# A change to a kernel

A Trainium2 kernel in Tile. Each change is traced through the code before it is run; then its result is given, and at the end why.

## The inputs

From the reference program:

~~~python
kernel_name = 'mk_xattn_ffn_d1_seqx_r4_a0ad05'
~~~

The reference program's inputs, by name, type and shape:

~~~text
x: float32 [4, 1024, 256]
ctx_1024: float32 [4, 77, 256]
L0_xattn_Wq: float32 [256, 256]
L0_xattn_Wkv: float32 [256, 512]
L0_xattn_Wout: float32 [256, 256]
L0_xattn_bout: float32 [256]
L0_ffn_w_fc: float32 [1024, 256]
L0_ffn_b_fc: float32 [1024]
L0_ffn_w_proj: float32 [256, 1024]
L0_ffn_b_proj: float32 [256]
~~~

## The kernel

This version passes the check below. Lines that stand in the diff are not repeated here, as marked.

~~~python
from collections import deque
from contextlib import ExitStack
import concourse.bass as bass
import concourse.tile as tile
from concourse import mybir
from concourse._compat import with_exitstack
from concourse.masks import make_identity
F32 = mybir.dt.float32
BF16 = mybir.dt.bfloat16
I32 = mybir.dt.int32
AF = mybir.ActivationFunctionType
ALU = mybir.AluOpType
AX = mybir.AxisListType
PSUM = bass.MemoryType.PSUM
P = 128
HEADS = 16
HD = 16
PAD = 32
HPC = P // HD
MXR = 1
HPG = 4
NG = HEADS // HPG
ICW = 512
EPS = 1e-5
NEG = -1e30
QBLK = 32
MBITS = 3
def merge(*lists):
    items = []
    for n, units in enumerate(lists):
        for i, u in enumerate(units):
            items.append(((i + 0.5) / len(units), n, u))
    items.sort(key=lambda t: t[:2])
    return [u for _, _, u in items]
@with_exitstack
def kernel_body(
    ctx: ExitStack,
    tc: tile.TileContext,
    x: bass.AP,
    mem: bass.AP,
    wq: bass.AP,
    wkv: bass.AP,
    wout: bass.AP,
    bout: bass.AP,
    w_fc: bass.AP,
    b_fc: bass.AP,
    w_proj: bass.AP,
    b_proj: bass.AP,
    out: bass.AP,
):
    nc = tc.nc
    B, N, D = x.shape
    M = mem.shape[1]
    HID = w_fc.shape[0]
    NT = N // P
    TT = B * NT
    KC = D // P
    HC = HID // P
    scale = HD ** -0.5
    xf = x.flatten_outer_dims()
    of = out.flatten_outer_dims()
    const = ctx.enter_context(tc.tile_pool(name="const", bufs=1))
# ... lines 63 to 87 stand in the diff
    tri = const.tile([P, ICW], F32, name="tri")
    nc.gpsimd.memset(tri, 0.0)
    nc.gpsimd.affine_select(
        out=tri[:, ZW:], in_=tri[:, ZW:], compare_op=ALU.is_ge, fill=NEG, base=0,
        pattern=[[-1, P]], channel_multiplier=1,
    )
    ones3 = const.tile([3, P], BF16, name="ones3")
    nc.gpsimd.memset(ones3, 1.0)
    ident4 = ident.rearrange("p (c r) -> p c r", r=PAD)
    negrow = const.tile([P, 1], F32, name="negrow")
    nc.vector.tensor_reduce(negrow, ident4[:, :, MXR], axis=AX.X, op=ALU.add, negate=True)
    identb = const.tile([P, P], BF16, name="identb")
    nc.vector.tensor_copy(identb, ident)
    NBIAS = 2 * D + HID
    bias3 = const.tile([3, NBIAS], BF16, name="bias3")
    B_OUT, B_PROJ, B_FC = 0, D, 2 * D
    def bias_parts(tile_of, lo, srcs):
        n = sum(src.shape[0] for src in srcs)
        braw = tile_of(n)
        at = 0
        for src in srcs:
            nc.scalar.dma_start(
                out=braw[:, at : at + src.shape[0]], in_=src.partition_broadcast(3)
            )
            at += src.shape[0]
        bacc_ = tile_of(n)
        part = tile_of(n).bitcast(BF16)[:, 0:n]
        into = bias3[:, lo : lo + n]
        def emit():
            for r in range(3):
                nc.vector.tensor_copy(part, braw)
                if r == 0:
                    nc.vector.tensor_scalar(bacc_, part, ident[0:3, 0:1], None, ALU.mult)
                else:
                    nc.vector.scalar_tensor_tensor(
                        bacc_ if r < 2 else into, part, ident[0:3, r : r + 1], bacc_,
                        ALU.mult, ALU.add,
                    )
                if r < 2:
                    nc.vector.tensor_sub(braw, braw, part)
# ... lines 128 to 136 stand in the diff
        v = small.tile([P, n], F32, name="v")
        nc.vector.tensor_scalar(v, mv[:, t0:t1, 1], EPS, None, ALU.add)
        y = small.tile([P, n], F32, name="y")
        nc.vector.tensor_scalar(
            y.bitcast(I32), v.bitcast(I32), -0.5, float(0x5F3759DF), ALU.mult, ALU.add
        )
        e = small.tile([P, n], F32, name="e")
        for step in range(3):
            nc.vector.tensor_mul(e, y, y)
# ... lines 146 to 157 stand in the diff
        )
# ... lines 159 to 170 stand in the diff
    mv2 = const.tile([P, TT, 2], F32, name="mv2")
    rstd2 = const.tile([P, TT], F32, name="rstd2")
# ... lines 173 to 186 stand in the diff
        KEYS = M + N
        NJ = -(-KEYS // P)
        NIC = N // ICW
        VP, VOFF, SUMROW = 2 * HD + 3, (0, 3), (1, PAD - 1)
        vaugs = [keep.tile([P, NJ, HPC * VP], F32, name=f"vaug{i}") for i in range(2)]
# ... lines 192 to 199 stand in the diff
        for i in range(2):
            nc.gpsimd.memset(qTs[i], 0.0)
        for i in range(2):
            nc.scalar.copy(kTs[i], negrow.broadcast_to([P, KEYS]))
        def clear_units():
            units = [lambda: nc.gpsimd.memset(vaugs[0], 1.0)]
            for i in range(2, NQK):
                units.append(lambda i=i: nc.gpsimd.memset(qTs[i], 0.0))
                units.append(
                    lambda i=i: nc.gpsimd.tensor_copy(kTs[i], negrow.broadcast_to([P, KEYS]))
                )
            return units + [lambda: nc.gpsimd.memset(vaugs[1], 1.0)]
        junk = keep.tile([P, ICW], BF16, name="junk")
        def s_tile(shape, dtype=F32):
# ... lines 214 to 258 stand in the diff
                    nc.tensor.matmul(
                        vp[:nj, :], xT[b][:, k, jt * P : jt * P + nj], wv[:, k, :],
                        start=(k == 0), stop=(k == KC - 1),
                    )
                base = vaugs[b % 2][:nj, jt, :]
                nc.scalar.copy(
                    bass.AP(
                        base.tensor, base.offset,
                        [base.ap[0], [VP, HPC], [VOFF[1], 2], [2, HD]],
                    ),
                    vp[:nj, :].rearrange("p (q e d) -> p q e d", e=2, d=HD),
                )
            return emit
# ... lines 272 to 282 stand in the diff
                for k in range(KC):
                    nc.tensor.matmul(
                        pp[:, :n],
                        w[:, k, hi * P : (hi + 1) * P],
                        xT[b][:, k, first + lo : first + lo + n],
# ... lines 288 to 310 stand in the diff
            return [qk_unit(hh, "k", p) for p in range(-(-KEYS // ICW))]
        def q_units(hh):
            return [qk_unit(hh, "q", p) for p in range(NIC)] + [move_unit(hh, "q")]
        def max_pieces():
            pieces = []
            for it in range(NT):
                n = M + (it + 1) * P
                many = -(-n // ICW)
                step = -(-n // (2 * many)) * 2
                cuts = [min(i * step, n) for i in range(many + 1)]
                pieces += [(it, cuts[i], cuts[i + 1], i, many) for i in range(many)]
            return pieces
        mxs = {}
        def max_matmul(kk, piece, c, sp):
            it, lo, hi, _, _ = piece
            rows = slice(c * PAD, (c + 1) * PAD)
            nc.tensor.matmul(
                sp[:, 0 : hi - lo], qTs[kk % NQK][rows, it * P : (it + 1) * P],
                kTs[kk % NQK][rows, lo:hi],
                start=True, stop=True,
            )
        def max_reduce(kk, piece, c, sp):
            it, lo, hi, i, many = piece
            w = hi - lo
            if i == 0:
                before = -3.0e38
            else:
                before = mxs[kk, it, c][:, i - 1 : i]
            if i == many - 1:
                col = (it // 4 * HPG + c) * 4 + it % 4
                into = mxps[kk % 2][:, col : col + 1]
                mask = tri[:, ICW - w : ICW]
            else:
                if i == 0:
                    mxs[kk, it, c] = small.tile([P, 2], F32, name="mx", bufs=8)
                into = mxs[kk, it, c][:, i : i + 1]
                mask = tri[:, 0:w]
            if i == 0 and many > 1:
                nc.vector.tensor_reduce(into, sp[:, 0:w], axis=AX.X, op=ALU.max)
            else:
                nc.vector.tensor_tensor_reduce(
                    junk[:, 0:w], sp[:, 0:w], mask, 1.0, before, ALU.add, ALU.max, into
                )
        def put_max(kk, half):
            mt = small.tile([P, PAD], F32, name="mt")
            nc.vector.transpose(mt, mxps[kk % 2])
            NQ, NI = P // PAD, ICW // P
            md = dram.tile([NQ, 2, HPG, NI, PAD], F32, name="md")
            nc.sync.dma_start(out=md.rearrange("q f c i j -> (q f c i) j"), in_=mt)
            nc.sync.dma_start(
                out=qTs[kk % NQK][MXR:P:PAD, half * ICW : (half + 1) * ICW].rearrange(
                    "c (i q j) -> c i q j", q=NQ, j=PAD
                ),
                in_=md[:, half].rearrange("q c i j -> c i q j"),
            )
        def score_pieces():
            pieces = []
            for ic in range(NIC):
                for t in range(NJ):
                    i0 = max(0, t * P - M, ic * ICW)
                    if i0 < (ic + 1) * ICW:
                        pieces.append((t, ic, i0, (ic + 1) * ICW))
            return pieces
        PIECES = score_pieces()
        LAST = {ic: max(n for n, p in enumerate(PIECES) if p[1] == ic) for ic in range(NIC)}
        pts, av = {}, {}
        def score_matmul(kk, n, c, st, e):
            t, ic, i0, i1 = PIECES[n]
            nj = min(P, KEYS - t * P)
            rows = slice(c * PAD, (c + 1) * PAD)
            nc.tensor.matmul(
                st[:nj, e, : i1 - i0], kTs[kk % NQK][rows, t * P : t * P + nj],
                qTs[kk % NQK][rows, i0:i1],
                start=True, stop=True,
            )
        def score_exp(kk, n, pair, st):
            t, ic, i0, i1 = PIECES[n]
            nj = min(P, KEYS - t * P)
            w = i1 - i0
            pt = ptp.tile([P, 2, ICW], F32, name="pt")
            nc.scalar.activation(pt[:nj, :, :w], st[:nj, :, :w], AF.Exp, scale=scale)
            base = i0 - (t * P - M)
            behind = min(w, nj - 1 - base)
            if behind > 0:
                nc.gpsimd.affine_select(
                    out=pt[:nj, :, :behind], in_=pt[:nj, :, :behind], compare_op=ALU.is_ge,
                    fill=0.0, base=base, pattern=[[0, 2], [1, behind]], channel_multiplier=-1,
                )
            pts[kk, n, pair] = pt
        def times_v(kk, n, part):
            b, g = divmod(kk, NG)
            t, ic, i0, i1 = PIECES[n]
            nj = min(P, KEYS - t * P)
            w = i1 - i0
            cut = w // 4 * 2 if w >= ICW // 2 else w
            lo, hi = (0, cut) if part == 0 else (cut, w)
            if t == 0 and part == 0:
                av[kk, ic] = ps_av.tile([P, ICW], F32, name="av_ps")
            acc = av[kk, ic]
            off = i0 - ic * ICW
            if lo < hi:
                for c in range(HPG):
                    v0 = (g * HPG + c) // 2 * VP + VOFF[c % 2]
                    nc.tensor.matmul(
                        acc[c * PAD : (c + 1) * PAD, off + lo : off + hi],
                        vaugs[b % 2][:nj, t, v0 : v0 + PAD],
                        pts[kk, n, c // 2][:nj, c % 2, lo:hi],
                        start=(t == 0 and part == 0),
                        stop=(n == LAST[ic]),
                        skip_group_check=True,
# ... lines 421 to 436 stand in the diff
            for e in range(2):
                nc.sync.dma_start(
# ... lines 439 to 507 stand in the diff
        ]
        w_units += [
            weight_unit(
                w_proj[r * P : (r + 1) * P, q * D : (q + 1) * D],
                wprT[:, q * KC : (q + 1) * KC, r * P : (r + 1) * P],
            )
            for r in range(D // P) for q in range(HID // D)
        ]
        MAXP = max_pieces()
        assert len(MAXP) == len(PIECES)
        STEPS = len(PIECES)
        HALF_AT = max(n for n, p in enumerate(MAXP) if p[0] < ICW // P)
        LAG = 2
        late = deque()
        LATER = 3
        clock = [0]
        pending = []
        carry = []
# ... lines 526 to 533 stand in the diff
            pending[:] = [p for p in pending if p[0] > clock[0]]
            for _, stage in sorted(due, key=lambda p: p[0]):
                stage()
        def first_step(n):
            st = ps_st.tile([P, 2, ICW], F32, name="st_ps")
            tops = [s_tile([P, ICW]), s_tile([P, ICW]), st[:, 0, :], st[:, 1, :]]
            for c, sp in enumerate(tops):
                max_matmul(0, MAXP[n], c, sp)
            for c, sp in enumerate(tops):
                max_reduce(0, MAXP[n], c, sp)
        def half_step(kk, n, pair):
            other = 1 - pair
            tops, st = [], None
            has_max, has_main = kk + 1 < B * NG, kk >= 0
            if has_main:
                st = ps_st.tile([P, 2, ICW], F32, name="st_ps")
            for e in range(2):
                if has_max:
                    tops.append(s_tile([P, ICW]))
                    max_matmul(kk + 1, MAXP[n], pair * 2 + e, tops[e])
                if has_main:
                    score_matmul(kk, n, other * 2 + e, st, e)
            for e, sp in enumerate(tops):
                max_reduce(kk + 1, MAXP[n], pair * 2 + e, sp)
            if has_main:
                score_exp(kk, n, other, st)
        def run(kk, extras):
# ... lines 561 to 569 stand in the diff
                        half_step(kk, n, pair)
                    elif pair == 0:
                        first_step(n)
                    if len(late) > LAG - 1:
                        k2, n2 = late[0]
                        times_v(k2, n2, pair)
                        if pair:
                            late.popleft()
                    if n == 1 and pair == 0 and kk >= 0:
                        put_max(kk, 1)
# ... lines 580 to 592 stand in the diff
        last = B * NG - 1
        pairs = B * NG // 2
        def bias_tile(n):
            return ptp.tile([P, 2, ICW], F32, name="pt").rearrange("p e n -> p (e n)")[0:3, 0:n]
# ... lines 597 to 703 stand in the diff
]
_OUTS = [((4, 1024, 256), "float32")]
def kernel(**inputs):
    import numpy as _np
    import concourse.bacc as _bacc
    import concourse.tile as _tile
    from concourse import mybir as _mybir
    from concourse.bass_utils import run_bass_kernel_spmd as _run
    nc = _bacc.Bacc("TRN2", target_bir_lowering=False, num_devices=1)
    arrays, args = {}, []
    for name in _INS:
        a = _np.ascontiguousarray(inputs[name])
        arrays[f"in_{name}_dram"] = a
        args.append(nc.dram_tensor(f"in_{name}_dram", a.shape, _mybir.dt.from_np(a.dtype), kind="ExternalInput").ap())
    for i, (shape, dtype) in enumerate(_OUTS):
        dt = _mybir.dt.from_np(_np.dtype(dtype))
        args.append(nc.dram_tensor(f"out_{i}_dram", shape, dt, kind="ExternalOutput").ap())
    with _tile.TileContext(nc) as tc:
        kernel_body(tc, *args)
    r = _run(nc, [arrays], core_ids=[0])
    got = tuple(r.results[0][f"out_{i}_dram"] for i in range(len(_OUTS)))
    return got[0]
~~~

## The check

Each version is built for the chip and then run in the instruction-level simulator with its race detector on. The run must end, and the outputs must be finite and agree with the reference within bounds. A version can fail by a data race, a semaphore race, a deadlock, NaN or inf, wrong values, a read of memory that it has not written, or a refusal by the build. The simulator fills memory that was never written with NaN and refuses most reads of bytes that still belong to an earlier tile. Tile gives a tile its slot at its first write; tiles of one tag take their slots in the order in which the code first writes them, while other ready work may be reordered; a deadlock over slots is found when the kernel is built.

## Change 1, to the kernel above

~~~diff
--- before.py
+++ after.py
@@ -63,25 +63,12 @@
     small = ctx.enter_context(tc.tile_pool(name="small", bufs=4))
     mode = ExitStack()
     mode.enter_context(tc.manual_schedule())
-    x_all = const.tile([P, TT, D], F32, name="x_all")
-    def load_x(t0, n):
-        nc.sync.dma_start(
-            out=x_all[:, t0 : t0 + n, :],
-            in_=xf[t0 * P : (t0 + n) * P, :].rearrange("(t p) d -> p t d", p=P),
-        )
-    for t0 in range(0, NT, 2):
-        load_x(t0, 2)
-    ctx_sb = const.tile([M, B, D], F32, name="ctx_sb")
-    nc.scalar.dma_start(out=ctx_sb, in_=mem.rearrange("b m d -> m b d"))
     wq_sb = const.tile([P, KC, D], F32, name="wq_sb")
     wk_sb = const.tile([P, KC, D], F32, name="wk_sb")
     wv = const.tile([P, KC, D], F32, name="wv")
     wo_sb = const.tile([P, KC, D], F32, name="wo_sb")
     for w, src in ((wk_sb, wkv[:, 0:D]), (wq_sb, wq), (wv, wkv[:, D : 2 * D]), (wo_sb, wout)):
         nc.scalar.dma_start(out=w, in_=src.rearrange("(k p) n -> p k n", p=P))
-    for b in range(1, B):
-        for half in range(2):
-            load_x(b * NT + half * NT // 2, NT // 2)
     ident = const.tile([P, P], F32, name="ident")
     make_identity(nc, ident)
     ZW = ICW - P
@@ -128,9 +115,9 @@
         return emit
     wfcT = const.tile([P, KC, HID], BF16, name="wfcT")
     wprT = const.tile([P, HC, D], BF16, name="wprT")
-    def stats(t, mv):
+    def stats(src, mv, t):
         st = small.tile([P, 6], F32, name="st")
-        nc.vector.bn_stats(st, x_all[:, t, :])
+        nc.vector.bn_stats(st, src)
         nc.vector.bn_aggr(mv[:, t, :], st)
     def inv_std(mv, rstd, t0, t1):
         n = t1 - t0
@@ -146,12 +133,14 @@
             nc.vector.tensor_mul(e, e, v)
             nc.vector.tensor_scalar(e, e, -0.5, 1.5, ALU.mult, ALU.add)
             nc.vector.tensor_mul(y if step < 2 else rstd[:, t0:t1], y, e)
-    def block_quant(pool, src, n, dst):
+    def quant_steps(src, n, tag):
         nb = n // QBLK
-        src3 = src.rearrange("p (n k) -> p n k", k=QBLK)
-        amax = small.tile([P, nb], F32, name=f"amax{n}")
-        nc.vector.tensor_reduce(amax, src3, axis=AX.X, op=ALU.max, apply_absolute_value=True)
-        mag = small.tile([P, nb], F32, name=f"mag{n}")
+        amax = small.tile([P, nb], F32, name=f"amax{tag}")
+        nc.vector.tensor_reduce(
+            amax, src.rearrange("p (n k) -> p n k", k=QBLK), axis=AX.X, op=ALU.max,
+            apply_absolute_value=True,
+        )
+        mag = small.tile([P, nb], F32, name=f"mag{tag}")
         nc.vector.tensor_scalar(
             mag.bitcast(I32), amax.bitcast(I32), 0x7F800000, 0x00400000,
             ALU.bitwise_and, ALU.bitwise_or,
@@ -159,12 +148,14 @@
         nc.vector.tensor_scalar(
             mag, mag, 1.5 * 2.0 ** -126, 2.0 ** (23 - MBITS), ALU.max, ALU.mult
         )
-        magb = mag.unsqueeze(2).broadcast_to([P, nb, QBLK])
-        up = pool.tile([P, n], F32, name=f"up{n}")
-        up3 = up.rearrange("p (n k) -> p n k", k=QBLK)
-        nc.vector.tensor_tensor(up3, src3, magb, ALU.add)
+        return mag
+    def quant_round(src, mag, dst):
+        n = src.shape[-1]
+        magb = mag.unsqueeze(2).broadcast_to([P, n // QBLK, QBLK])
+        src3 = src.rearrange("p (n k) -> p n k", k=QBLK)
+        nc.vector.tensor_tensor(src3, src3, magb, ALU.add)
         nc.gpsimd.tensor_tensor(
-            dst.rearrange("p (n k) -> p n k", k=QBLK), up3, magb, ALU.subtract
+            dst.rearrange("p (n k) -> p n k", k=QBLK), src3, magb, ALU.subtract
         )
     mv1 = const.tile([P, TT, 2], F32, name="mv1")
     rstd1 = const.tile([P, TT], F32, name="rstd1")
@@ -173,14 +164,19 @@
     with ExitStack() as actx:
         ap = lambda name, bufs, **kw: actx.enter_context(tc.tile_pool(name=name, bufs=bufs, **kw))
         keep = ap("keep", 1)
-        xtp = ap("xtp", 2)
-        osp = ap("osp", 3)
+        xtp = ap("xtp", 1)
+        xnp = ap("xnp", 2)
+        osp = ap("osp", 2)
         opp = ap("opp", 3)
         rbp = ap("rbp", 1)
+        X2 = 10
+        xrp = ap("xrp", X2)
+        HBUF = 4
+        hp_ = ap("hp", HBUF)
+        ffn = ap("ffn", 2)
         dram = ap("dram", 2, space=bass.MemoryType.DRAM)
         work = ap("work", 3)
-        ptp = ap("ptp", 7)
-        wst = ap("wst", 2)
+        ptp = ap("ptp", 6)
         ps_st = ap("ps_st", 2, space=PSUM)
         ps_av = ap("ps_av", 1, space=PSUM)
         ps_s = ap("ps_s", 3, space=PSUM)
@@ -192,8 +188,7 @@
         NQK = 4
         qTs = [keep.tile([P, N], F32, name=f"qT{i}") for i in range(NQK)]
         kTs = [keep.tile([P, KEYS], F32, name=f"kT{i}") for i in range(NQK)]
-        q_st = keep.tile([P, N], F32, name="q_st")
-        k_st = keep.tile([P, KEYS], F32, name="k_st")
+        qk_st = keep.tile([P, KEYS], F32, name="qk_st")
         mxps = [keep.tile([P, 2 * HPG * NT // 2], F32, name=f"mxp{i}") for i in range(2)]
         for i in range(2):
             nc.gpsimd.memset(mxps[i], 0.0)
@@ -214,45 +209,70 @@
             return ps_s.tile(shape, dtype, tag="s", name="s_ps")
         xT, o_pk, sums = {}, {}, {}
         normed = {b: 0 for b in range(B)}
-        def stats_unit(b, half):
+        projected = {b: 0 for b in range(B)}
+        HN = NT // 2
+        xn = {}
+        def cost(us, unit):
+            first = unit[0] if isinstance(unit, list) else unit
+            first.cost = us
+            return unit
+        def load_unit(b, half):
             def emit():
-                n = NT // 2
-                for t in range(b * NT + half * n, b * NT + (half + 1) * n):
-                    stats(t, mv1)
-                if half == 1:
-                    inv_std(mv1, rstd1, b * NT, (b + 1) * NT)
+                t0 = b * NT + half * HN
+                xn[b, half] = xnp.tile([P, HN, D], F32, name="xn")
+                for i in range(0, HN, 2):
+                    nc.sync.dma_start(
+                        out=xn[b, half][:, i : i + 2, :],
+                        in_=xf[(t0 + i) * P : (t0 + i + 2) * P, :].rearrange(
+                            "(t p) d -> p t d", p=P
+                        ),
+                    )
             return emit
+        def stats_unit(b, part):
+            def emit():
+                half, i = divmod(part * 2, HN)
+                for j in range(i, i + 2):
+                    stats(xn[b, half][:, j, :], mv1, b * NT + half * HN + j)
+                if i + 2 == HN:
+                    inv_std(mv1, rstd1, b * NT + half * HN, b * NT + (half + 1) * HN)
+            return cost(1.5, emit)
         def norm_unit(b, it):
             t = b * NT + it
-            xhs = []
+            got = {}
             def scale_rows():
                 xh = work.tile([P, D], F32, name="xh")
                 nc.vector.tensor_scalar(
-                    xh, x_all[:, t, :], mv1[:, t, 0:1], rstd1[:, t : t + 1],
+                    xh, xn[b, it // HN][:, it % HN, :], mv1[:, t, 0:1], rstd1[:, t : t + 1],
                     ALU.subtract, ALU.mult,
                 )
-                xhs.append(xh)
+                got["xh"] = xh
             def turn():
-                xh = xhs.pop()
+                if it == 0:
+                    assert b == 0 or projected[b - 1] == 2 * KC
+                    xT[b] = xtp.tile([P, KC, KEYS], F32, name="xT")
                 tp = s_tile([P, KC, P])
                 for k in range(KC):
-                    nc.tensor.transpose(tp[:, k, :], xh[:, k * P : (k + 1) * P], ident)
+                    nc.tensor.transpose(tp[:, k, :], got["xh"][:, k * P : (k + 1) * P], ident)
                 nc.scalar.copy(xT[b][:, :, M + it * P : M + (it + 1) * P], tp)
                 normed[b] += 1
-            return [scale_rows, turn]
+            return cost(0.8, [scale_rows, turn])
         def mem_unit(b):
-            def emit():
-                xT[b] = xtp.tile([P, KC, KEYS], F32, name="xT")
+            got = {}
+            def fetch():
+                got["m"] = work.tile([P, D], F32, name="xh")
+                nc.sync.dma_start(out=got["m"][:M, :], in_=mem[b])
+            def turn():
                 tp = s_tile([P, KC, M])
                 for k in range(KC):
                     nc.tensor.transpose(
-                        tp[:, k, :], ctx_sb[:, b, k * P : (k + 1) * P], ident[0:M, 0:M]
+                        tp[:, k, :], got["m"][:M, k * P : (k + 1) * P], ident[0:M, 0:M]
                     )
                 nc.scalar.copy(xT[b][:, :, 0:M], tp)
-            return emit
+                normed[b] += 1
+            return cost(0.5, [fetch, turn])
         def v_unit(b, jt):
             def emit():
-                assert normed[b] == NT
+                assert normed[b] == NT + 1
                 nj = min(P, KEYS - jt * P)
                 vp = s_tile([P, D])
                 for k in range(KC):
@@ -272,11 +292,11 @@
         def qk_unit(hh, which, part):
             def emit():
                 b, hi = divmod(hh, KC)
-                assert normed[b] == NT
+                assert normed[b] == NT + 1
                 if which == "q":
-                    w, st, first, total = wq_sb, q_st, M, N
+                    w, first, total = wq_sb, M, N
                 else:
-                    w, st, first, total = wk_sb, k_st, 0, KEYS
+                    w, first, total = wk_sb, 0, KEYS
                 lo = part * ICW
                 n = min(ICW, total - lo)
                 pp = s_tile([P, ICW])
@@ -288,23 +308,26 @@
                         start=(k == 0),
                         stop=(k == KC - 1),
                     )
-                nc.scalar.copy(st[:, lo : lo + n], pp[:, :n])
-            return emit
+                nc.scalar.copy(qk_st[:, lo : lo + n], pp[:, :n])
+                projected[b] += lo + n == total
+            return cost(1.0, emit)
         def move_unit(hh, which):
             def emit():
-                st, into = (q_st, qTs) if which == "q" else (k_st, kTs)
+                into, n = (qTs, N) if which == "q" else (kTs, KEYS)
                 GR = HPG * HD
                 for i in range(2):
                     t = into[(hh * 2 + i) % NQK]
-                    nc.sync.dma_start(out=t[0:P:2, :], in_=st[i * GR : (i + 1) * GR, :])
+                    nc.sync.dma_start(out=t[0:P:2, :], in_=qk_st[i * GR : (i + 1) * GR, 0:n])
                     if which == "q":
                         nc.sync.dma_start(out=t[MXR:P:PAD, :], in_=t[MXR + 2 : P : PAD, :])
             return emit
         def batch_units(b):
-            return (
-                [stats_unit(b, 0), mem_unit(b), stats_unit(b, 1)]
-                + [norm_unit(b, it) for it in range(NT)]
-            )
+            first = [load_unit(b, 0), load_unit(b, 1)]
+            units = []
+            for half in range(2):
+                units += [stats_unit(b, half * HN // 2 + i) for i in range(HN // 2)]
+                units += [norm_unit(b, half * HN + i) for i in range(HN)]
+            return first, units + [mem_unit(b)]
         def v_units(b):
             return [v_unit(b, jt) for jt in range(NJ)]
         def k_units(hh):
@@ -421,16 +444,15 @@
                     )
             if n == LAST[ic] and part == 1:
                 pack(b, ic, g, av.pop((kk, ic)))
-        SPH = P // HEADS
-        sums_of = {}
+        packed = {}
+        divided = set()
         def pack(b, ic, g, acc):
             if g == 0:
                 o_pk[b, ic] = opp.tile([P, KC, ICW], F32, name="o_pk")
                 sums[b, ic] = dram.tile([HEADS, ICW], F32, name="sums")
-            sums_of[b, ic] = g + 1
+            hi, h = divmod(g * HPG, HPC)
             o_st = osp.tile([P, ICW], F32, name="o_st")
             nc.scalar.copy(o_st, acc)
-            hi, h = divmod(g * HPG, HPC)
             nc.sync.dma_start(
                 out=o_pk[b, ic][h * HD : (h + HPG) * HD, hi, :], in_=o_st[0:P:2, :]
             )
@@ -439,69 +461,152 @@
                     out=sums[b, ic][g * HPG + e : (g + 1) * HPG : 2, :],
                     in_=o_st[e * PAD + SUMROW[e] : P : 2 * PAD, :],
                 )
-        divided = set()
+            packed[b, ic] = g + 1
+        x2 = {}
+        done = {"out": 0, "round": 0, "wout": 0, "begun": 0}
+        SPH = P // HEADS
         def divide_unit(b, ic):
             got = {}
             def fetch():
-                assert sums_of[b, ic] == NG
-                sm = small.tile([P, ICW // SPH], F32, name="sm")
+                got["sm"] = small.tile([P, ICW // SPH], F32, name="sm", bufs=2)
                 nc.sync.dma_start(
-                    out=sm, in_=sums.pop((b, ic)).rearrange("h (s j) -> (h s) j", s=SPH)
+                    out=got["sm"], in_=sums.pop((b, ic)).rearrange("h (s j) -> (h s) j", s=SPH)
                 )
-                got["sm"] = sm
             def invert():
-                r = small.tile([P, ICW // SPH], F32, name="r")
+                r = small.tile([P, ICW // SPH], F32, name="r", bufs=2)
                 nc.vector.reciprocal(r, got["sm"])
-                rd = dram.tile([HEADS, ICW], F32, name="rd")
-                nc.sync.dma_start(out=rd.rearrange("h (s j) -> (h s) j", s=SPH), in_=r)
-                got["rd"] = rd
-            def spread():
-                rb = rbp.tile([P, KC, ICW], F32, name="rb")
-                for h in range(HEADS):
-                    nc.sync.dma_start(
-                        out=rb[h % HPC * HD : (h % HPC + 1) * HD, h // HPC, :],
-                        in_=got["rd"][h, :].partition_broadcast(HD),
-                    )
-                got["rb"] = rb
-            def scale_sums():
-                o = o_pk[b, ic]
-                for k in range(KC):
-                    nc.gpsimd.tensor_tensor(o[:, k, :], o[:, k, :], got["rb"][:, k, :], ALU.mult)
-                divided.add((b, ic))
-            fetch.ready = lambda: sums_of.get((b, ic)) == NG
-            return [fetch, invert, spread, lambda: None, scale_sums]
+                got["rd"] = dram.tile([HEADS, ICW], F32, name="rd")
+                nc.sync.dma_start(out=got["rd"].rearrange("h (s j) -> (h s) j", s=SPH), in_=r)
+                got["rb"] = rbp.tile([P, KC, ICW], F32, name="rb")
+            def spread(h):
+                def emit():
+                    for i in range(h, h + 2):
+                        nc.sync.dma_start(
+                            out=got["rb"][i % HPC * HD : (i % HPC + 1) * HD, i // HPC, :],
+                            in_=got["rd"][i, :].partition_broadcast(HD),
+                        )
+                return emit
+            def scale_sums(k):
+                def emit():
+                    o = o_pk[b, ic][:, k, :]
+                    nc.vector.tensor_mul(o, o, got["rb"][:, k, :])
+                    if k == KC - 1:
+                        divided.add((b, ic))
+                return emit
+            fetch.ready = lambda: packed.get((b, ic)) == NG
+            stages = [fetch, (4, invert)]
+            stages += [(LATER if h == 0 else 1, spread(h)) for h in range(0, HEADS, 2)]
+            return cost(0.6, stages + [(4, scale_sums(0)), (1, scale_sums(1))])
         def wout_unit(b, it):
-            def emit():
-                t = b * NT + it
-                assert (b, it * P // ICW) in divided
+            t = b * NT + it
+            ic = it * P // ICW
+            def fetch():
+                x2[t] = xrp.tile([P, D], F32, name="x2")
+                nc.sync.dma_start(out=x2[t], in_=xf[t * P : (t + 1) * P, :])
+            def project():
                 yp = s_tile([P, D])
                 for k in range(KC):
                     nc.tensor.matmul(
-                        yp, o_pk[b, it * P // ICW][:, k, it * P % ICW : it * P % ICW + P],
-                        wo_sb[:, k, :],
+                        yp, o_pk[b, ic][:, k, it * P % ICW : it * P % ICW + P], wo_sb[:, k, :],
                         start=(k == 0), stop=False,
                     )
                 nc.tensor.matmul(yp, ones3, bias3[:, B_OUT : B_OUT + D], start=False, stop=True)
-                nc.vector.tensor_add(x_all[:, t, :], x_all[:, t, :], yp)
-                stats(t, mv2)
-            emit.ready = lambda: (b, it * P // ICW) in divided
-            return emit
-        def end_units(b):
-            return [wout_unit(b, it) for it in range(NT)]
+                nc.vector.tensor_add(x2[t], x2[t], yp)
+                stats(x2[t], mv2, t)
+                done["wout"] += 1
+            fetch.ready = lambda: (b, ic) in divided and len(x2) - done["out"] < X2
+            return cost(1.8, [fetch, project])
+        def wout_units(b, half):
+            return [wout_unit(b, half * HN + i) for i in range(HN)]
+        xqT, hs, rooted = {}, {}, set()
+        def root_unit(b, half):
+            def emit():
+                inv_std(mv2, rstd2, b * NT + half * HN, b * NT + (half + 1) * HN)
+                rooted.add(b * NT // HN + half)
+            emit.ready = lambda: done["wout"] >= b * NT + (half + 1) * HN
+            return cost(1.5, emit)
+        def in_unit(t):
+            got = {}
+            def quantize():
+                done["begun"] += 1
+                xh = work.tile([P, D], F32, name="xh")
+                nc.vector.tensor_scalar(
+                    xh, x2[t], mv2[:, t, 0:1], rstd2[:, t : t + 1], ALU.subtract, ALU.mult
+                )
+                got["xq"] = ffn.tile([P, D], BF16, name="xq")
+                quant_round(xh, quant_steps(xh, D, "x"), got["xq"])
+            def turn():
+                tp = s_tile([P, KC, P], BF16)
+                for k in range(KC):
+                    nc.tensor.transpose(tp[:, k, :], got["xq"][:, k * P : (k + 1) * P], identb)
+                xqT[t] = ffn.tile([P, KC, P], BF16, name="xqT", bufs=HBUF + 1)
+                nc.scalar.copy(xqT[t], tp)
+            quantize.ready = lambda: t // HN in rooted and done["begun"] - len(hs) <= HBUF
+            return cost(1.6, [quantize, turn])
+        def hidden_unit(tiles):
+            def emit():
+                for t in tiles:
+                    hp = ps_st.tile([P, 2, ICW], F32, name="st_ps")
+                    for n in range(HID // ICW):
+                        for k in range(KC):
+                            nc.tensor.matmul(
+                                hp[:, n, :], xqT[t][:, k, :],
+                                wfcT[:, k, n * ICW : (n + 1) * ICW],
+                                start=(k == 0), stop=False,
+                            )
+                        nc.tensor.matmul(
+                            hp[:, n, :], ones3,
+                            bias3[:, B_FC + n * ICW : B_FC + (n + 1) * ICW],
+                            start=False, stop=True,
+                        )
+                    hs[t] = hp_.tile([P, HID], F32, name="h")
+                    nc.scalar.activation(
+                        hs[t], hp.rearrange("p e n -> p (e n)"), AF.Gelu
+                    )
+            emit.ready = lambda: (
+                all(t in xqT for t in tiles) and len(hs) + len(tiles) - done["round"] <= HBUF
+            )
+            return cost(1.4 * len(tiles), emit)
+        def out_unit(t):
+            got = {}
+            def largest():
+                got["mag"] = quant_steps(hs[t], HID, "h")
+            def rounding():
+                got["hq"] = ffn.tile([P, HID], BF16, name="hq")
+                quant_round(hs[t], got["mag"], got["hq"])
+                done["round"] += 1
+            def turn():
+                tp = s_tile([P, HC, P], BF16)
+                for k in range(HC):
+                    nc.tensor.transpose(tp[:, k, :], got["hq"][:, k * P : (k + 1) * P], identb)
+                got["hT"] = ffn.tile([P, HC, P], BF16, name="hT")
+                nc.scalar.copy(got["hT"], tp)
+            def project():
+                yp = s_tile([P, D])
+                for k in range(HC):
+                    nc.tensor.matmul(
+                        yp, got["hT"][:, k, :], wprT[:, k, :], start=(k == 0), stop=False
+                    )
+                nc.tensor.matmul(yp, ones3, bias3[:, B_PROJ : B_PROJ + D], start=False, stop=True)
+                nc.vector.tensor_add(x2[t], x2[t], yp)
+                nc.sync.dma_start(out=of[t * P : (t + 1) * P, :], in_=x2[t])
+                done["out"] += 1
+            largest.ready = lambda: t in hs
+            return cost(4.4, [largest, (1, rounding), turn, project])
         def weight_unit(src, into):
             got = {}
             def fetch():
-                got["w"] = wst.tile([P, D], F32, name="wf")
+                got["w"] = xrp.tile([P, D], F32, name="x2")
                 nc.sync.dma_start(out=got["w"], in_=src)
             def quantize():
-                got["wb"] = wst.tile([P, D], BF16, name="wfb")
-                block_quant(wst, got["w"], D, got["wb"])
+                got["wb"] = ffn.tile([P, D], BF16, name="xq")
+                quant_round(got["w"], quant_steps(got["w"], D, "x"), got["wb"])
             def turn():
                 tp = s_tile([P, KC, P], BF16)
                 for k in range(KC):
                     nc.tensor.transpose(tp[:, k, :], got["wb"][:, k * P : (k + 1) * P], identb)
                 nc.scalar.copy(into, tp)
-            return [fetch, quantize, turn]
+            return cost(1.6, [fetch, quantize, turn])
         w_units = [
             weight_unit(w_fc[r * P : (r + 1) * P, :], wfcT[:, :, r * P : (r + 1) * P])
             for r in range(HID // P)
@@ -526,8 +631,11 @@
         def begin(unit):
             stages = unit if isinstance(unit, list) else [unit]
             stages[0]()
-            for i, stage in enumerate(stages[1:]):
-                pending.append((clock[0] + (i + 1) * LATER, stage))
+            at = clock[0]
+            for stage in stages[1:]:
+                delay, stage = stage if isinstance(stage, tuple) else (LATER, stage)
+                at += delay
+                pending.append((at, stage))
         def tick():
             clock[0] += 1
             due = [p for p in pending if p[0] <= clock[0]]
@@ -561,9 +669,11 @@
             extras = carry + list(extras)
             carry.clear()
             todo = deque(extras)
-            spots = 2 * STEPS
+            first = lambda u: u[0] if isinstance(u, list) else u
+            price = lambda u: getattr(first(u), "cost", 0.2)
+            ready = lambda u: getattr(first(u), "ready", lambda: True)()
+            rate = sum(price(u) for u in extras) / (2 * STEPS - 2)
             share = 0.0
-            ready = lambda u: getattr(u[0] if isinstance(u, list) else u, "ready", lambda: True)
             for n in range(STEPS):
                 for pair in range(2):
                     if kk >= 0:
@@ -580,13 +690,11 @@
                     if n == HALF_AT + 2 and pair == 0 and kk + 1 < B * NG:
                         put_max(kk + 1, 0)
                     tick()
-                    share += len(extras) / spots
-                    while (
-                        todo
-                        and len(extras) - len(todo) < share - 1e-6
-                        and ready(todo[0])()
-                    ):
-                        begin(todo.popleft())
+                    share += rate
+                    while todo and share > 0 and ready(todo[0]):
+                        u = todo.popleft()
+                        share -= price(u)
+                        begin(u)
                 if kk >= 0:
                     late.append((kk, n))
             carry.extend(todo)
@@ -597,107 +705,72 @@
         biases = [
             bias_parts(bias_tile, B_OUT, [bout, b_proj]), bias_parts(bias_tile, B_FC, [b_fc]),
         ]
-        for u in batch_units(0):
-            if isinstance(u, list):
-                for stage in u:
-                    stage()
-            else:
-                u()
+        loads, units = batch_units(0)
+        for u in loads + units:
+            for stage in u if isinstance(u, list) else [u]:
+                stage()
         for u in k_units(0) + [move_unit(0, "k")] + q_units(0) + biases:
             u()
         run(-1, clear_units()[:1] + k_units(1) + v_units(0) + clear_units()[1:])
         for kk in range(last + 1):
             b, g = divmod(kk, NG)
-            extras = []
-            if kk % 2 == 0 and kk // 2 + 1 < pairs:
-                extras += [move_unit(kk // 2 + 1, "k")] + q_units(kk // 2 + 1)
-            wouts = []
-            if g == 0 and b > 0:
-                wouts = end_units(b - 1)
-                extras += [divide_unit(b - 1, 1)]
-            if b + 1 < B:
+            f = b - 1
+            extras, qs, loads, norms = [], [], [], []
+            if kk % 2 == 0:
+                if kk // 2 + 1 < pairs:
+                    extras.append(move_unit(kk // 2 + 1, "k"))
+                    qs = q_units(kk // 2 + 1)
+            if g == 0 and b + 1 < B:
+                loads, norms = batch_units(b + 1)
+            vs = v_units(b + 1) if b + 1 < B else []
+            if f >= 0 and g == 0:
+                extras.append(divide_unit(f, 1))
+            if f >= 0:
+                T = range(f * NT, (f + 1) * NT)
                 if g == 0:
-                    extras += batch_units(b + 1) + wouts
-                elif g >= 2:
-                    vs = v_units(b + 1)
-                    extras += vs[:5] if g == 2 else vs[5:]
+                    extras += loads + wout_units(f, 0) + qs + [root_unit(f, 0)]
+                    extras += merge(norms, wout_units(f, 1)) if norms else wout_units(f, 1)
+                    extras += [root_unit(f, 1)]
+                elif g == 1:
+                    extras += [in_unit(t) for t in T[:HN]] + [hidden_unit(T[:HN])]
+                    extras += [out_unit(T[0])] + [in_unit(t) for t in T[HN:]]
+                elif g == 2:
+                    extras += merge(vs[:5], [out_unit(t) for t in T[1:HN]]) + qs
+                    extras += [hidden_unit(T[HN:])]
+                else:
+                    extras += merge(vs[5:], [out_unit(t) for t in T[HN:]])
             else:
-                extras += wouts
-            if b == 0:
                 n = -(-len(w_units) // NG)
-                extras += w_units[g * n : (g + 1) * n]
-            if kk % 2 == 1 and (kk + 3) // 2 < pairs:
-                extras += k_units((kk + 3) // 2)
+                side = w_units[g * n : (g + 1) * n]
+                if g == 0:
+                    extras += loads + side[:2] + qs + norms + side[2:]
+                else:
+                    extras += side[:2] + qs + side[2:]
+                    extras += vs[:5] if g == 2 else vs[5:] if g == 3 else []
+            if kk % 2 == 1:
+                if (kk + 3) // 2 < pairs:
+                    extras += k_units((kk + 3) // 2)
             if g == NG - 1:
-                extras += [divide_unit(b, 0)]
+                extras.append(divide_unit(b, 0))
             run(kk, extras)
         while late:
             k2, n2 = late.popleft()
             times_v(k2, n2, 0)
             times_v(k2, n2, 1)
-        assert not carry
-        begin(divide_unit(B - 1, 1))
-        while pending:
+        T = range((B - 1) * NT, B * NT)
+        todo = list(carry) + wout_units(B - 1, 0) + [root_unit(B - 1, 0)]
+        todo.insert(0, divide_unit(B - 1, 1))
+        chain = lambda ts: [f for t in ts for f in (in_unit(t), hidden_unit([t]), out_unit(t))]
+        todo += merge(chain(T[:HN]), wout_units(B - 1, 1)) + [root_unit(B - 1, 1)]
+        todo += chain(T[HN:])
+        while todo or pending:
             tick()
-        for u in end_units(B - 1):
-            u()
+            for u in list(todo):
+                if getattr(u[0] if isinstance(u, list) else u, "ready", lambda: True)():
+                    todo.remove(u)
+                    begin(u)
+                    break
     mode.close()
-    inv_std(mv2, rstd2, 0, TT)
-    ffn = ctx.enter_context(tc.tile_pool(name="ffn", bufs=3))
-    ps_h = ctx.enter_context(tc.tile_pool(name="ps_h", bufs=2, space=PSUM))
-    ps_t = ctx.enter_context(tc.tile_pool(name="ps_t", bufs=1, space=PSUM))
-    ps_y = ctx.enter_context(tc.tile_pool(name="ps_y", bufs=2, space=PSUM))
-    xqT, hq = {}, {}
-    def in_unit(t):
-        xh = ffn.tile([P, D], F32, name="xh2")
-        nc.vector.tensor_scalar(
-            xh, x_all[:, t, :], mv2[:, t, 0:1], rstd2[:, t : t + 1], ALU.subtract, ALU.mult
-        )
-        xq = ffn.tile([P, D], BF16, name="xq")
-        block_quant(ffn, xh, D, xq)
-        tp = ps_t.tile([P, KC, P], BF16, name="xt_ps")
-        for k in range(KC):
-            nc.tensor.transpose(tp[:, k, :], xq[:, k * P : (k + 1) * P], identb)
-        xqT[t] = ffn.tile([P, KC, P], BF16, name="xqT")
-        nc.scalar.copy(xqT[t], tp)
-    def hid_unit(t):
-        hp = ps_h.tile([P, HID], F32, name="h_ps")
-        src = xqT.pop(t)
-        for n in range(HID // ICW):
-            cols = slice(n * ICW, (n + 1) * ICW)
-            for k in range(KC):
-                nc.tensor.matmul(
-                    hp[:, cols], src[:, k, :], wfcT[:, k, cols], start=(k == 0), stop=False
-                )
-            nc.tensor.matmul(
-                hp[:, cols], ones3, bias3[:, B_FC + n * ICW : B_FC + (n + 1) * ICW],
-                start=False, stop=True,
-            )
-        h = ffn.tile([P, HID], F32, name="h")
-        nc.scalar.activation(h, hp, AF.Gelu)
-        hq[t] = ffn.tile([P, HID], BF16, name="hq")
-        block_quant(ffn, h, HID, hq[t])
-    def out_unit(t):
-        src = hq.pop(t)
-        tp = ps_t.tile([P, HC, P], BF16, name="ht_ps")
-        for k in range(HC):
-            nc.tensor.transpose(tp[:, k, :], src[:, k * P : (k + 1) * P], identb)
-        hT = ffn.tile([P, HC, P], BF16, name="hT")
-        nc.scalar.copy(hT, tp)
-        yp = ps_y.tile([P, D], F32, name="y_ps")
-        for k in range(HC):
-            nc.tensor.matmul(yp, hT[:, k, :], wprT[:, k, :], start=(k == 0), stop=False)
-        nc.tensor.matmul(yp, ones3, bias3[:, B_PROJ : B_PROJ + D], start=False, stop=True)
-        y = ffn.tile([P, D], F32, name="y_sb")
-        nc.vector.tensor_add(y, x_all[:, t, :], yp)
-        nc.sync.dma_start(out=of[t * P : (t + 1) * P, :], in_=y)
-    for t in range(TT + 2):
-        if t < TT:
-            in_unit(t)
-        if 1 <= t <= TT:
-            hid_unit(t - 1)
-        if t >= 2:
-            out_unit(t - 2)
 _INS = [
     "x", "ctx_1024", "L0_xattn_Wq", "L0_xattn_Wkv", "L0_xattn_Wout", "L0_xattn_bout",
     "L0_ffn_w_fc", "L0_ffn_b_fc", "L0_ffn_w_proj", "L0_ffn_b_proj",
~~~

### Trace

1. Hunks in order.
 - x_all, load_x and ctx_sb go. x now arrives through xnp ("xn", 2 slots).
 - stats takes its source.
 - block_quant becomes quant_steps plus an in-place quant_round.
 - Pools: xtp 1, osp 2, ptp 6, wst removed. New: xrp (x2, 10), hp_ (h, 4), ffn (2; xqT 5). `work` ("xh") stays at 3.
 - q_st and k_st become one qk_st.
 - Units gain costs. norm_unit stays staged, with xh; mem_unit becomes staged, with xh.
 - pack and divide_unit are restaged; wout, root, in, hidden and out units are interleaved with attention.
 - begin takes per-stage delays; run admits units by accumulated share.
 - The driver lists and tail are rewritten; the separate FFN phase and its PSUM pools go.

2. Space, in KiB per partition, with HID=1024 (hp is [P,2,512]) and KEYS at most 1152. Constants are about 22, keep about 59, xtp 9, xnp 8, osp 4, opp 12, rbp 4, xrp 10, hp_ 16, ffn about 12, work 3, ptp 24. The sum is about 183 plus `small`, below the roughly 208 usable. PSUM loses pools. Space closes.

3. In-place quantization: `nc.vector.tensor_tensor(src3, src3, magb, ALU.add)`, then gpsimd subtracts magb. Both operands are SBUF, so the GpSimd ban on PSUM is respected. In out_unit, src is hs[t], already gelu output and no longer needed. In in_unit it is xh, a private copy. The values equal the old up tile. This closes.

4. qk_st shared by k and q. k_units(hh) fill it in odd kk; `move_unit(hh, "k")` heads the following even kk, then q_units overwrite it and move q. The deque and carry keep that order, and Tile orders DMA read against overwrite. At start-up k_units(0), move, q_units(0) run first; k_units(1) come later in run(-1). Closed.

5. xT with one slot: `assert b == 0 or projected[b - 1] == 2 * KC`, that is 4. For batch 2 at kk=4, projected[1] needs k2 (kk=1), q2 (kk=2), k3 (kk=3) and q3 (kk=4). In kk=4 `qs` stands before the norms. v_units(1) ran in kk=2 and 3. The assertion holds.

6. Startup biases take pt tiles: bias_parts calls tile_of three times, twice over, making 6, exactly ptp's 6. No score step runs before they are emitted. Closed.

7. STEPS. For M up to 128, PIECES is 5 (ic 0) + 9 (ic 1) = 14, and MAXP is 3 + 4·2 + 3 = 14. Each run has 28 ticks and rate is sum/26.

8. When is divide_unit(0,0) started? Run 3 (b=0, g=3): four weight units 6.4, four v units 0.8, three k units 3.0, divide 0.6, sum 10.8, rate 0.415. The divide is last, so share must pass 10.2: tick 25. Its ready test was met at n=6. The stages add 4 + 3 + 7·1 + 4 + 1 = 19 ticks, so `divided.add` for (0,0) comes at tick 16 of run 4.

9. Run 4 (b=1, g=0, f=0): move 0.2, divide(0,1) 0.6, loads 0.4, wouts 7.2, qs 2.2, root 1.5, norms (4·1.5 + 8·0.8 + 0.5 = 12.9) merged with wouts 7.2, root 1.5. Sum 33.7, rate 1.296. divide(0,1) waits for piece (3,13), popped at n=1 pair 1, tick 4, and so finishes at tick 23. The loop is head-of-line: `while todo and share > 0 and ready(todo[0])`. Share has no cap.

10. Could late wouts push qs into the next run, leaving max_matmul with old qTs? At tick 16 share is 20.7 − 1.2 = 19.5. Four wouts and the qs all begin there, before the run ends. That closes. At tick 19 the four project stages run, root(0,0) begins, and share is about 12.5.

11. Merge order from there: stats, stats, wout, norm0, norm1, norm2, wout, norm3, stats, stats, wout, norm4, norm5, norm6, wout, norm7, mem. The two stats go at tick 19, leaving 9.5. The first wout of half 1 needs (0,1) in divided, so the queue stops until tick 23, where share is 9.5 + 5.2 = 14.7. One pass of the while loop then takes wout (12.9), norm0 to norm2 (10.5), wout (8.7), norm3 (7.9), two stats (4.9), wout (3.1), norm4 to norm6 (0.7), wout. Seven norm units begin in a single tick.

12. What does that do to xh? Each `scale_rows` writes a new `work.tile([P, D], F32, name="xh")` at once, but its reader `turn` is pending at +3, tick 26. `work` has 3 slots. norm3's DVE write thus needs norm0's slot, whose last reader is a TensorE transpose three ticks later in the code.

13. Can TensorE reach that transpose? Tick 23 is n=11 pair 0. Next, half_step(4, 11, 1) writes two s tiles, and their max_reduce sits on VectorE behind norm3's scale_rows. half_step(4, 12, 0) needs two more s tiles; ps_s has 3, so the fourth waits for a max_reduce. The Trainium skill's PSUM page calls the VectorE queue strict FIFO, and its tensor-engine page says MATMULs start and complete in program order. So VectorE waits for the transpose of norm0, and TensorE waits, ahead of that transpose, for VectorE. That is a cycle if the emitted order is kept. The body is under `tc.manual_schedule()`, whose rules are not printed; a scheduler that hoists max_reduce past the blocked write would escape it.

14. Remaining places. Weight units: xq has 2 slots; in run 0 their spacing is about 1.9 ticks against three between quantize and turn, and a tie runs the older turn first, so it fits. in_units in run 5 have rate about 1 and spacing 1.6; the third comes no earlier than the first's turn. x2 is bounded by `len(x2) - done["out"] < X2`, h by HBUF, and xqT needs at most 5. qs in g=2 stands before hidden_unit, after out_units whose hs exist. These close.

15. Weighing: values and space look sound. The one overcommitment is xh in run 4, reached again in run 8: seven writers against three slots, readers emitted later. Under the manually fixed order this is a slot deadlock, found while building. The doubt is whether Tile may reorder round it. The forecast is a deadlock.

Verdict before the run: it deadlocks (chance of passing: 35 in 100).

### Result

The version deadlocked.

~~~text
DeadlockException: Deadlock detected!
Tile xh_3399 (needed by I-3400, InstTensorScalarPtr from kernel.py::244) is waiting for a slot of tag 'xh' (without tag= or offset=, a tile's tag is its name) of pool 'work' (bufs=3); all of that tag's slots are held by xh_3391, xh_3393, xh_3395.
Tile s_ps_3464 (needed by I-3465, InstMatmult from kernel.py::350) is waiting for a slot of tag 's' of pool 'ps_s' (bufs=3); all of that tag's slots are held by s_ps_3441, s_ps_3444, s_ps_3461.
If the tiles on a line above must be live at the same time, raise bufs= for their tag or give some of them another tag.
  line 794, in kernel: with _tile.TileContext(nc) as tc:
~~~

## Trying a fix

Steps 11 to 13 found it: `xh_3399` is norm3's write in `scale_rows`, the held `xh_3391`, `xh_3393` and `xh_3395` are norm0 to norm2, and `s_ps_3464` is a later `max_matmul` tile in the same cycle. A similar slip sits in `rbp`: a divide begun at tick 26 still spreads when the next divide first writes `rb`.

~~~diff
--- before.py
+++ after.py
@@ -169,5 +169,5 @@
         osp = ap("osp", 2)
         opp = ap("opp", 3)
-        rbp = ap("rbp", 1)
+        rbp = ap("rbp", 2)
         X2 = 10
         xrp = ap("xrp", X2)
@@ -176,5 +176,5 @@
         ffn = ap("ffn", 2)
         dram = ap("dram", 2, space=bass.MemoryType.DRAM)
-        work = ap("work", 3)
+        work = ap("work", 10)
         ptp = ap("ptp", 6)
         ps_st = ap("ps_st", 2, space=PSUM)
~~~

Tick 23 opens seven `xh` tiles, tick 24 norm7's and tick 25 the memory unit's: nine live before the turns of tick 26, so ten slots suffice. Two `rb` slots let the overlapping divides of runs 8 and 12 and of the tail proceed. The two pools add 7 and 4 KiB, to about 194 plus `small`, below 208. The tail's third `xq` holds up only GpSimd. Left-out lines and unseen values remain the risk; a pass is likely. Chance of passing: 82 in 100.

The patched version passed the check.

The run confirms the patch as a whole; neither pool's hunk was tested alone, so the need for a second `rb` slot rests on the tick count, and the patched version was not run on a chip. More slots cure the fault, add no order and keep the change, at about 11 KiB per partition. `run` still lets `share` grow without a cap, so another queue order or another M, N or B needs the count again.

## Why change 1 failed

The deciding rule, one tag sharing `bufs` slots, stands in the message. The kernel before the change delayed `turn` too, and its share had no cap either, but its norm units stood ahead of the wout units that wait for a divide, so no share was saved up before them.

The pool `rbp` has its own rule, found by counting and shown by no message: a first write that waits for a slot must not stand, in one queue, ahead of a write that the slot's holder still needs. The change spreads `rb` over eight stages. In run 8 the second divide's first `rb` DMA comes at tick 11, the older divide's last at tick 12, both on the sync queue. Before the change one `spread` stage issued all of these DMAs together, so they could not interleave.

On a chip. The build stops while the instructions are being ordered, so no program exists and nothing reaches a chip.

The trace in hindsight. Steps 11 to 13 decided it. Step 15 goes too far with "The one overcommitment is xh": by the counts of steps 8 and 9, divide(0,1) first writes its `rb` at tick 11 of run 4, while divide(0,0) holds the pool's one slot until tick 16. There that is likely only a wait, since the older spreads are emitted first; in run 8 the order turns over. Step 13's doubt, whether the order could be changed to escape, is settled: the build reported the deadlock. The message gives no run or tick, but its `xh` ids, two apart with one gap of four, fit the burst of step 11: three norm units, a wout unit, then a fourth norm unit.

To carry over. When staged units write a tile now and emit its reader ticks later, and a budget admits them, count how many can begin before the first reader is emitted, above all after the queue's head was blocked, and compare that with the tag's slots. A count above the slots may be only a wait; it is a deadlock when the read that frees a slot itself depends, through the queues, on the write that waits for it.
